# A change to a kernel

A Trainium2 kernel in raw Bass. Each change is traced through the code before it is run; then its result is given, and at the end why.

## The inputs

From the reference program:

~~~python
kernel_name = 'mk_macaron_d2_jaxref_r8_a78b52'
~~~

The reference program's inputs, by name, type and shape:

~~~text
L0_attn_x: float32 [16, 256, 128]
L0_attn_qkv_w: float32 [384, 128]
L0_attn_qkv_b: float32 [384]
L0_attn_out_w: float32 [128, 128]
L0_attn_out_b: float32 [128]
L0_ffn_wqkv: float32 [2, 128, 1536]
L0_ffn_q_scale: float32 [2, 64]
L0_ffn_k_scale: float32 [2, 64]
L0_ffn_wo: float32 [2, 512, 128]
L0_ffn_ln_g: float32 [2, 128]
L0_ffn_ln_b: float32 [2, 128]
L0_ffn_w1: float32 [2, 128, 682]
L0_ffn_b1: float32 [2, 682]
L0_ffn_w2: float32 [2, 341, 128]
L0_ffn_b2: float32 [2, 128]
L1_attn_qkv_weight: float32 [384, 128]
L1_attn_proj_weight: float32 [128, 128]
L1_attn_proj_bias: float32 [128]
L1_ffn_wr: float32 [128, 8]
L1_ffn_br: float32 [8]
L1_ffn_w1: float32 [8, 128, 512]
L1_ffn_b1: float32 [8, 512]
L1_ffn_w2: float32 [8, 512, 128]
L1_ffn_b2: float32 [8, 128]
~~~

## The kernel

This version passes the check below. Parts that the changes do not touch are left out, as marked.

~~~python
from contextlib import ExitStack
import numpy as np
# ... lines 3 to 8 stand in the diff
ACT = mybir.ActivationFunctionType
AX = mybir.AxisListType.X
SEQS, T, D = 16, 256, 128
LANES = 2
TURNS = SEQS // LANES
TILES = T // 128
P = 128
HEADS, DH, WIN = 8, 64, 64
INNER = HEADS * DH
# ... lines 18 to 24 left out
AH, ADH = 16, 8
SLOT = 32
O_TILE = (AH - 1) * (ADH + 1) + P
# ... lines 28 to 33 stand in the diff
MASKED = -1e30
LN_SET = "natural_log_exp_and_others"
LN_RATE = dict(x_in=1, mean_ready=1, centered=1, squared=1, var_ready=1, log_var=1, rstd=1, normed=1)
LAYER_RATE = dict(
    h_hi=2, h_lo=2, qk_ready=1, qk_sb=1, v_ready=1, v_sb=1, sq_sb=1, ss=1, ss_max=1, ln_ss=1, rnorm=1,
    t_cos=1, t_sin=1, t_sum=1, qk_rot=1, qkT_ready=1, qT_sb=1, kT_sb=1, q_bf=1, k_bf=1, s_ready=3, s_max=3,
# ... lines 40 to 49 left out
ATTN_RATE = LN_RATE | dict(
# ... lines 51 to 59 stand in the diff
PHASES = [("ffn", ffn_rates()), ("attn", ATTN_RATE), ("ffn", ffn_rates()),
          ("moe", MOE_RATE), ("lin", LIN_RATE), ("moe", MOE_RATE)]
def shape_constants():
# ... lines 63 to 80 left out
    eye = np.eye(P)
# ... lines 82 to 85 left out
    pos = np.arange(T)
    slopes = 0.5 ** np.arange(AH)
    qc, kc = np.zeros((P, T)), np.zeros((P, AH // 4, T))
    lo_q, lo_k = np.zeros((P, 1)), np.zeros((P, 1))
    sgn = np.where(pos < P, 1.0, -1.0)
    for s in range(4):
# ... lines 92 to 98 left out
        lo_q[r + 8:r + 16] = -1.0
# ... lines 100 to 109 stand in the diff
        at[k] = (n, n + v.shape[1])
        n += v.shape[1]
    return np.concatenate([v.astype(np.float32) for v in parts.values()], 1), at
def build(nc, io, at):
    ctx = ExitStack()
    with ctx:
        def sb(name, shape, dt=F32, on=ctx):
            return on.enter_context(nc.sbuf_tensor(name, shape, dt))
        def sem(name):
            return ctx.enter_context(nc.semaphore(name))
        lanes = range(LANES)
        R = [ctx.enter_context(nc.psum_tensor(f"psum{L}", [P, 4, 512], F32)) for L in lanes]
        X = sb("x_all", [P, SEQS, T])
        Xl = [sb(f"x{L}", [P, T]) for L in lanes]
        Y = [sb(f"y{L}", [P, T + 1]) for L in lanes]
        cen = [sb(f"centered{L}", [P, T]) for L in lanes]
# ... lines 126 to 128 left out
        work = [sb(f"work{L}", [P, 6144]) for L in lanes]
        A = [w[:, 0:2048] for w in work]
        B = [w[:, 2048:4096] for w in work]
        C = [w[:, 4096:6144] for w in work]
        sm = [sb(f"small{L}", [P, 256]) for L in lanes]
# ... lines 134 to 142 left out
        ones = sb("mean_weights", [P, P])
        one_col = sb("one_col", [P, 2])
        eps = sb("eps", [P, 1])
        half_ln = sb("half_ln", [P, 1])
        eye = sb("eye", [P, P])
# ... lines 148 to 155 left out
        slopeb = sb("slope_eye_bf", [P, AH, P], BF16)
# ... lines 157 to 163 stand in the diff
        lb_ = sb("lin_out_bias", [P, 1])
        lnb = sb("ln_b", [P, DEPTH])
        lng = sb("ln_g", [P, DEPTH])
# ... lines 167 to 175 stand in the diff
        aw_hi, aw_lo = sb("attn_w_hi", [P, AW], F32R), sb("attn_w_lo", [P, AW], F32R)
# ... lines 177 to 181 left out
        hh = [sb(f"h_hi{L}", [P, T], F32R) for L in lanes]
        hl = [sb(f"h_lo{L}", [P, T], F32R) for L in lanes]
        oh = [sb(f"o_hi{L}", [P, 4, T], F32R) for L in lanes]
        ol = [sb(f"o_lo{L}", [P, 4, T], F32R) for L in lanes]
        with ExitStack() as ffn_only:
# ... lines 187 to 189 left out
            Vw = [sb(f"v{L}", [P, TILES * HEADS * (DH + 1) + P], F32, ffn_only) for L in lanes]
# ... lines 191 to 211 stand in the diff
            base["x_out"] += 1
            rate = PHASES[ph][1]
            def value(name, k=1):
                return turn * rate[name] + (base[name] + k)
            return value
# ... lines 217 to 222 left out
            return C[L][:, (t % 4) * 512:(t % 4 + 1) * 512]
# ... lines 224 to 234 stand in the diff
            for q in range(4):
                sp.dma_start(xin[:, 8 * q:8 * q + 8, :], x_t[:, 8 * q:8 * q + 8, :]).then_inc(x_loaded, 16)
            sp.wait_ge(pads, 3)
            for l in range(DEPTH):
                sp.dma_start(raw_qkv[:, l, :], io["wqkv"][l]).then_inc(w_loaded, 16)
# ... lines 240 to 242 left out
                for g in range(2):
                    a = o2 - o1 + g * HC * P
                    sp.dma_start(r[:, a:a + HID], io["w1"][l][:, g * HID:(g + 1) * HID]).then_inc(w_loaded, 16)
                for c in range(HC):
                    n = min(P, HID - c * P)
                    a = o3 - o1 + c * P
                    sp.dma_start(r[0:n, a:a + P], io["w2"][l][c * P:c * P + n, :]).then_inc(w_loaded, 16)
# ... lines 250 to 259 stand in the diff
                sp.dma_start(out_t[:, 4 * q:4 * q + 4, :], xin[:, 4 * q:4 * q + 4, :]).then_inc(stored, 16)
            sp.wait_ge(stored, 16 * 8)
        def load_small(eng):
            n = 0
            def load(dst, src):
                nonlocal n
                n += 1
                eng.dma_start(dst, src, allow_slow_non_contiguous=True).then_inc(small_loaded, 16)
# ... lines 268 to 276 left out
            for l in range(DEPTH):
                for g in range(2):
                    for c in range(HC):
                        m = min(P, HID - c * P)
# ... lines 281 to 293 stand in the diff
# ... lines 294 to 297 left out
            pool.memset(ones[:, :], 1.0 / D).then_inc(ready, 1)
# ... lines 299 to 304 stand in the diff
            def ffn(ph):
                with pool.Fori(0, TURNS) as turn:
                    v = counter(ph, turn)
                    for l in range(DEPTH):
                        for L in lanes:
# ... lines 310 to 313 left out
                            for g in range(4):
                                for s in range(2):
                                    o_, i_ = slice(32 * s, 32 * s + 32), slice(32 - 32 * s, 64 - 32 * s)
                                    last = pool.tensor_tensor(
                                        b[:, g, :, o_], a[:, g, :, i_],
                                        t[:, g, o_].unsqueeze(1).to_broadcast([P, HEADS, 32]), ALU.mult)
# ... lines 320 to 325 stand in the diff
                act.wait_ge(S["centered"][L], v("centered", k))
                act.activation(sqr[L][:, :], cen[L][:, :], ACT.Square).then_inc(S["squared"][L], 1)
# ... lines 328 to 333 left out
            def layer_norm(v, k):
                for L in lanes:
                    ln_stages(v, k, L)
                for L in lanes:
                    ln_rstd(v, k, L)
# ... lines 339 to 388 left out
            def attn(ph):
                with act.Fori(0, TURNS) as turn:
# ... lines 391 to 398 left out
                    for t in range(AH):
                        for L in lanes:
# ... lines 401 to 403 left out
                            act.activation(APT(L, t), R[L][:, t % 3, :], ACT.Exp).then_inc(S["p_sb"][L], 1)
# ... lines 405 to 424 stand in the diff
                    act.preload_act_table_set(LN_SET)
                    layer_norm(v, 1)
                    for L in lanes:
                        act.wait_ge(S["qk_ready"][L], v("qk_ready", 1))
                        act.activation(A[L][:, 0:T], R[L][:, 0, 0:T], ACT.Relu).then_inc(S["qT_sb"][L], 1)
                        act.wait_ge(S["v_ready"][L], v("v_ready", 1))
                        act.activation(A[L][:, T:3 * T], R[L][:, 1, :], ACT.Relu).then_inc(S["v_sb"][L], 1)
            def load(dst, src):
                act.dma_start(dst, src, allow_slow_non_contiguous=True).then_inc(c_loaded, 16)
# ... lines 434 to 436 left out
            load(lo_q[:, :], const("lo_q"))
# ... lines 438 to 444 stand in the diff
# ... lines 445 to 447 left out
            act.wait_ge(ready, 6)
            act.wait_ge(xT_sb, 8)
# ... lines 450 to 458 stand in the diff
            def link(ins):
                steps[0] += 1
                ins.then_inc(chain, 1)
                dve.wait_ge(chain, steps[0])
            def split(hi, lo, src):
                link(dve.tensor_copy(hi, src))
                return dve.tensor_tensor(lo, src, hi.bitcast(F32), ALU.subtract)
# ... lines 466 to 480 left out
            for q in range(8):
# ... lines 482 to 488 stand in the diff
                link(dve.tensor_scalar(Tq[:, c, :], part("qc"), bq[:, c:c + 1], None, ALU.add))
# ... lines 490 to 509 left out
                dve.tensor_tensor(cen[L][:, :], src, R[L][:, 3, 0:T], ALU.subtract).then_inc(S["centered"][L], 1)
# ... lines 511 to 514 left out
                dve.tensor_tensor(cen[L][:, :], cen[L][:, :], rst[L][:, :], ALU.mult).then_inc(S["normed"][L], 1)
                dve.wait_ge(S["normed"][L], v("normed", k))
                dve.tensor_copy(hh[L][:, :], cen[L][:, :]).then_inc(S["h_hi"][L], 1)
# ... lines 518 to 538 left out
                            dve.tensor_copy(hh[L][:, :], Y[L][:, 0:T]).then_inc(S["h_hi"][L], 1)
# ... lines 540 to 558 left out
                            dve.tensor_tensor(C[L], C[L], B[L], ALU.add).then_inc(S["t_sum"][L], 1)
# ... lines 560 to 593 left out
                            dve.tensor_copy(mT[L][0:2 * HEADS, :], R[L][0:2 * HEADS, 2, 0:T]).then_inc(S["mT_sb"][L], 1)
# ... lines 595 to 627 left out
                            dve.tensor_copy(oh[L][:, 0:HC, :], U[L][:, :, :]).then_inc(S["u_hi"][L], 1)
# ... lines 629 to 645 left out
            def ln_front(ph, v, turn):
                x_in(v, turn)
                for L in lanes:
                    dve.wait_ge(S["x_in"][L], v("x_in"))
                    center(v, 1, L, Xl[L][:, :])
                for L in lanes:
                    normed_split(v, 1, 1, L)
            def attn(ph):
                with dve.Fori(0, TURNS) as turn:
# ... lines 655 to 711 left out
                    for L in lanes:
# ... lines 713 to 768 stand in the diff
                    ln_front(ph, v, turn)
                    for L in lanes:
                        dve.wait_ge(S["s_ready"][L], v("s_ready"))
                        dve.tensor_tensor(B[L][:, 0:P], R[L][:, 2, 0:P], block[:, :], ALU.mult).then_inc(S["m_hi"][L], 1)
# ... lines 773 to 788 left out
                    for L in lanes:
                        dve.wait_ge(S["proj_ready"][L], v("proj_ready"))
                        dve.scalar_tensor_tensor(out=X[:, turn * LANES + L, :], in0=R[L][:, 0, 0:T], scalar=lb_[:, 0:1],
                                                 in1=Xl[L][:, :], op0=ALU.add, op1=ALU.add).then_inc(S["x_out"][L], 1)
# ... lines 793 to 797 left out
# ... lines 798 to 810 stand in the diff
                    .then_inc(xo_sb, 1)
        @block_.tensor
        def _(pe):
            def three(out, w_hi, w_lo, x_hi, x_lo, first, last):
                pe.matmul(out, w_hi, x_hi, start=first, stop=False)
                pe.matmul(out, w_lo, x_hi, start=False, stop=False)
                return pe.matmul(out, w_hi, x_lo, start=False, stop=last)
            def mean(v, k, L, src):
# ... lines 819 to 823 left out
            def outer_norm(v):
                for L in lanes:
                    pe.wait_ge(S["x_in"][L], v("x_in"))
                    mean(v, 1, L, Xl[L][:, :])
                for L in lanes:
                    var(v, 1, L)
            pe.wait_ge(c_loaded, 16 * N_C)
            for q in range(8):
                if q % 2 == 0:
                    pe.wait_ge(x_loaded, 16 * 4)
                for n in range(4):
# ... lines 835 to 841 stand in the diff
# ... lines 842 to 971 left out
            def attn(ph):
                wq, wk, wv, wo = 0, 4 * P, 8 * P, 9 * P
                with pe.Fori(0, TURNS) as turn:
# ... lines 975 to 1046 left out
                    for L in lanes:
# ... lines 1048 to 1050 left out
                        last.then_inc(S["oT_ready"][L], 1)
                    for L in lanes:
                        pe.wait_ge(S["oT_lo"][L], v("oT_lo"))
# ... lines 1054 to 1106 stand in the diff
                    v = counter(ph, turn)
                    outer_norm(v)
                    for L in lanes:
                        pe.wait_ge(S["h_lo"][L], v("h_lo"))
                        three(R[L][:, 0, 0:T], lw_hi[:, wq:wq + P], lw_lo[:, wq:wq + P], hh[L][:, :], hl[L][:, :],
                              True, True).then_inc(S["qk_ready"][L], 1)
                        for t in range(TILES):
                            ts_, ws = slice(t * P, (t + 1) * P), slice(wkv, wkv + 2 * P)
# ... lines 1115 to 1134 left out
                              True, True).then_inc(S["proj_ready"][L], 1)
# ... lines 1136 to 1145 stand in the diff
                for n in range(4):
# ... lines 1147 to 1154 left out
    consts, at = shape_constants()
    w = f["L0_attn_qkv_w"].reshape(AH, 3, ADH, D)
    bias = f["L0_attn_qkv_b"].reshape(AH, 3, ADH)
# ... lines 1158 to 1164 left out
    lin_w = np.concatenate([f["L1_attn_qkv_weight"], f["L1_attn_proj_weight"]], 0).T
# ... lines 1166 to 1172 left out
        ew2=f["L1_ffn_w2"], eb2=f["L1_ffn_b2"])
    arrays = {k: np.ascontiguousarray(a) for k, a in arrays.items()}
    nc = bacc.Bacc("TRN2", target_bir_lowering=False, num_devices=1)
    io = {k: nc.dram_tensor(f"in_{k}", a.shape, F32, kind="ExternalInput").ap() for k, a in arrays.items()}
# ... lines 1177 to 1180 left out
~~~

## The check

Each version is built for the chip and then run in the instruction-level simulator with its race detector on. The run must end, and the outputs must be finite and agree with the reference within bounds. A version can fail by a data race, a semaphore race, a deadlock, NaN or inf, wrong values, a read of memory that it has not written, or a refusal by the build. The simulator fills memory that was never written with NaN and refuses most reads of bytes that still belong to an earlier tile.

## Change 1, to the kernel above

~~~diff
--- before.py
+++ after.py
@@ -3,6 +3,7 @@
 import concourse.bass as bass
 from concourse import mybir
 F32 = mybir.dt.float32
+I32 = mybir.dt.int32
 F32R = mybir.dt.float32r
 BF16 = mybir.dt.bfloat16
 ALU = mybir.AluOpType
@@ -28,6 +29,11 @@
 ROW_POS, ROW_ONE, ROW_MHI, ROW_MLO = 24, 25, 26, 27
 NE, EF = 8, 512
 EC = EF // P
+TT = SEQS * TILES
+ROWS = TT + NE - 1
+SLOTS = ROWS * P
+PAIRS = SEQS // 2
+EW = EF + EC * P + EC
 LH = 32
 LDH = D // LH
 EPS = 1e-5
@@ -51,9 +57,7 @@
     h_hi=1, h_lo=1, qk_ready=1, t_cos=2, qT_sb=2, qk_rot=2, v_ready=1, v_sb=1, s_ready=4, s_max=4, m_hi=1, m_lo=1,
     mT_ready=1, mT_sb=1, st_ready=AH, p_sb=AH, o_ready=AH, o_rec=1, o_sb=1, oT_ready=1, oT_hi=1, oT_lo=1,
     proj_ready=1, x_out=1)
-MOE_RATE = LN_RATE | dict(
-    h_hi=1, h_lo=1, qk_ready=1, ss=1, ss_max=1, t_cos=1, t_sin=1, t_sum=1, qk_rot=1, qkT_ready=1, mT_sb=1,
-    mT_ready=1, up_ready=NE, gelu_sb=NE, u_hi=NE, u_lo=NE, down_ready=NE, u_sb=NE + 1, oT_ready=1, x_out=1)
+MOE_RATE = dict(x_out=1)
 LIN_RATE = LN_RATE | dict(
     h_hi=1, h_lo=1, qk_ready=1, v_ready=1, qT_sb=1, v_sb=1, s_ready=1, m_hi=1, m_lo=1, o_ready=1,
     t_sum=1, o_rec=1, o_sb=1, oT_hi=1, oT_lo=1, proj_ready=1, x_out=1)
@@ -100,10 +104,12 @@
         lo_k[r + 16:r + 24] = -1.0
     slope_eye = np.concatenate([-2.0 * m * eye for m in slopes], 1)
     block = (p // LDH == f // LDH).astype(np.float32)
-    order = np.tile(np.arange(NE, 0, -1), (P, TILES))
+    order = np.tile(np.arange(NE, 0, -1), (P, TT))
+    before = (p < f).astype(np.float32)
+    row_no = np.tile(np.repeat(np.arange(ROWS), NE), (P, 1))
     parts = dict(rot=rot, masks=np.concatenate([st0, st1, s0, s1], 1), relu=np.concatenate([relu_pf, relu_fp], 1),
                  qc=qc, sel=sel.reshape(P, -1), slope_eye=slope_eye,
-                 eye=eye, kc=kc.reshape(P, -1), lo_q=lo_q, lo_k=lo_k, block=block, order=order,
+                 eye=eye, kc=kc.reshape(P, -1), lo_q=lo_q, lo_k=lo_k, block=block, order=order, before=before, row_no=row_no,
                  parity=np.stack([np.arange(P) < DH, np.arange(P) >= DH], 1))
     at, n = {}, 0
     for k, v in parts.items():
@@ -157,7 +163,6 @@
         lo_q, lo_k = sb("lo_q", [P, 1]), sb("lo_k", [P, 1])
         Tq, Tk = sb("q_rows", [P, 4, T]), sb("k_rows", [P, 4, T])
         block = sb("block", [P, P])
-        order = sb("order", [P, TILES, NE])
         bq, bk = sb("bias_q", [P, 4]), sb("bias_k", [P, 4])
         bv = sb("bias_v", [P, D])
         ab = sb("attn_out_bias", [P, 1])
@@ -167,9 +172,8 @@
         b1 = sb("b1", [P, DEPTH, 2 * HC])
         b2 = sb("b2", [P, DEPTH])
         wr = sb("router", [P, NE])
-        br = sb("router_bias", [P, TILES, NE])
-        eb1 = sb("expert_b1", [P, NE, EC])
-        eb2 = sb("expert_b2", [NE, D])
+        wr_eye = sb("router_eye", [P, NE + P])
+        br = sb("router_bias", [P, NE])
         AW = 4 * P * 2 + 2 * P
         LW = 4 * P
         FW = 3 * INNER + 4 * P + 2 * HC * P + HC * P
@@ -191,21 +195,55 @@
             V = [w[:, 0:TILES * HEADS * (DH + 1)].rearrange("p (t h d) -> p t h d", t=TILES, h=HEADS) for w in Vw]
             fw_hi = sb("ffn_w_hi", [P, DEPTH, FW], F32R, ffn_only)
             fw_lo = sb("ffn_w_lo", [P, DEPTH, FW], F32R, ffn_only)
-        ew_hi = sb("expert_w_hi", [P, 2, NE, EF], F32R)
-        ew_lo = sb("expert_w_lo", [P, 2, NE, EF], F32R)
+        ew = sb("expert_w", [P, NE, EW])
+        eb1 = sb("expert_b1", [P, NE, EC])
+        eb2 = sb("expert_b2", [P, NE, D])
+        order = sb("order", [P, TT, NE])
+        before = sb("rows_before", [P, P])
+        row_no = sb("row_no", [P, ROWS, NE])
+        beforeb = sb("rows_before_bf", [P, P], BF16)
+        onesb = sb("ones_bf", [P, P], BF16)
+        score = sb("scores", [P, TT, NE])
+        pick = sb("picked", [P, TT, NE])
+        pickb = sb("picked_bf", [P, TT, NE], BF16)
+        rt = [sb(f"route{n}", [P, TT, NE]) for n in range(3)]
+        top = sb("top", [P, TT])
+        posf = sb("position_f", [P, TT])
+        pos = sb("position", [P, TT], I32)
+        ecount = sb("expert_counts", [P, 8, NE])
+        eint = sb("expert_counts_int", [P, NE], I32)
+        row_ge = sb("row_ge", [P, ROWS, NE])
+        rowf = sb("row_expert_f", [P, ROWS])
+        rowe = sb("row_expert", [P, ROWS], I32)
+        hrows = work[1][:, 0:TT * D].rearrange("p (t d) -> p t d", d=D)
+        mh = [work[0][:, 1024 + 512 * n:1536 + 512 * n] for n in range(2)]
+        mq = [work[0][:, 2048 + 512 * n:2560 + 512 * n] for n in range(2)]
+        wbuf = [work[0][:, 3072 + EW * n:3072 + EW * (n + 1)] for n in range(2)]
+        xtile = [sb(f"tile_x{n}", [P, D]) for n in range(4)]
+        xT = [sb(f"tile_xT{n}", [P, P]) for n in range(2)]
+        gT = [sb(f"tile_g{n}", [P, EC, P]) for n in range(2)]
+        yrow = [sb(f"tile_y{n}", [P, D]) for n in range(2)]
         lw_hi, lw_lo = sb("lin_w_hi", [P, LW], F32R), sb("lin_w_lo", [P, LW], F32R)
         o1, o2, o3 = 3 * INNER, 3 * INNER + 4 * P, 3 * INNER + 4 * P + 2 * HC * P
         xin = work[0][:, 0:4096].rearrange("p (n d) -> p n d", d=D)
         raw_qkv = work[1][:, 0:2 * o1].rearrange("p (l n) -> p l n", l=2)
         raw_rest = [work[0][:, 4096:4096 + FW - o1], work[1][:, 2 * o1:2 * o1 + FW - o1]]
-        raw_lin = work[0][:, NE * EF:NE * EF + LW]
+        raw_lin = work[0][:, 0:LW]
         part = lambda name: stage[:, at[name][0]:at[name][1]]
-        raw_e = [work[L][:, 0:NE * EF].rearrange("p (e f) -> p e f", e=NE) for L in lanes]
+        Wb = [ew[:, :, 0:EF], ew[:, :, EF:EF + EC * P], ew[:, :, EF + EC * P:EW]]
+        bank = lambda n: R[n // 4][:, n % 4, :]
         S = {name: [sem(f"{name}{L}") for L in lanes] for name in sorted(set().union(*[r for _, r in PHASES]))}
         x_loaded, w_loaded, small_loaded, c_loaded = sem("x_loaded"), sem("w_loaded"), sem("small_loaded"), sem("c_loaded")
         pads, ready, xT_ready, xT_sb = sem("pads"), sem("ready"), sem("xT_ready"), sem("xT_sb")
         lbw, fold, chain = sem("lbw"), sem("fold"), sem("chain")
-        ew_loaded, ew_split = sem("ew_loaded"), sem("ew_split")
+        lw_loaded, lw_split, ew_loaded = sem("lw_loaded"), sem("lw_split"), sem("ew_loaded")
+        m_mean, m_cen, m_sq, m_var, m_log, m_rstd, m_h = [sem(f"moe_{n}") for n in
+            ("mean", "centered", "squared", "var", "log", "rstd", "normed")]
+        m_routed, m_score, m_rows, m_pick, m_rank, m_pos = [sem(f"moe_{n}") for n in
+            ("routed", "score", "rows", "pick", "rank", "pos")]
+        m_scattered, m_xin, m_xt, m_xT, m_w, m_up, m_g = [sem(f"moe_{n}") for n in
+            ("scattered", "tile_in", "tile_t", "tile_T", "tile_w", "up", "gelu")]
+        m_down, m_y, m_yout, m_back, m_yT = [sem(f"moe_{n}") for n in ("down", "y", "y_out", "back", "y_T")]
         xo_ready, xo_sb, stored = sem("xo_ready"), sem("xo_sb"), sem("stored")
         def counter(ph, turn):
             base = {n: sum(r.get(n, 0) for _, r in PHASES[:ph]) * TURNS for n in S}
@@ -224,11 +262,14 @@
         def AV(L):
             return Vw[L][:, 0:TILES * AH * (ADH + 1)]\
                 .rearrange("p (t h d) -> p t h d", t=TILES, h=AH)
-        def EG(L):
-            return A[L][:, 0:EC * T].rearrange("p (c t) -> p c t", c=EC)
+        def const(name):
+            return io["consts"][:, at[name][0]:at[name][1]]
         block_ = ctx.enter_context(nc.Block())
-        N_C = 8 + 12
-        N_SMALL = 26
+        N_C = 7 + 12
+        N_SMALL = 23
+        N_ZERO = 2
+        h_sorted = nc.dram_tensor("h_sorted", (SLOTS, D), F32).ap()
+        y_sorted = nc.dram_tensor("y_sorted", (SLOTS, D), F32).ap()
         @block_.sync
         def _(sp):
             x_t = io["x"].rearrange("b (n p) d -> p (b n) d", p=P)
@@ -250,10 +291,34 @@
             for L in lanes:
                 v = counter(3, 0)
                 sp.wait_ge(S["x_out"][L], v("x_out", 0))
-            sp.dma_start(raw_e[0], io["ew1"].rearrange("e h f -> h e f")).then_inc(ew_loaded, 16)
-            sp.dma_start(raw_e[1].rearrange("p e (c n) -> p e c n", c=EC),
-                         io["ew2"].rearrange("e (c p) n -> p e c n", p=P)).then_inc(ew_loaded, 16)
-            sp.dma_start(raw_lin, io["lin_w"]).then_inc(ew_loaded, 16)
+            sp.dma_start(raw_lin, io["lin_w"]).then_inc(lw_loaded, 16)
+            sp.dma_start(order[:, :, :].rearrange("p t e -> p (t e)"), const("order")).then_inc(lw_loaded, 16)
+            sp.dma_start(before[:, :], const("before")).then_inc(lw_loaded, 16)
+            sp.dma_start(row_no[:, :, :].rearrange("p r e -> p (r e)"), const("row_no")).then_inc(lw_loaded, 16)
+            sp.dma_start(Wb[0], io["ew1"].rearrange("e h f -> h e f")).then_inc(ew_loaded, 16)
+            for e in range(NE):
+                sp.dma_start(Wb[1][:, e, :].rearrange("p (c n) -> p c n", c=EC),
+                             io["ew2"][e].rearrange("(c p) n -> p c n", p=P)).then_inc(ew_loaded, 16)
+            sp.dma_start(eb1[:, :, :], io["eb1"].rearrange("e (c p) -> p e c", p=P), allow_slow_non_contiguous=True)                .then_inc(ew_loaded, 16)
+            sp.dma_start(eb2[:, :, :].rearrange("p e d -> p (e d)"),
+                         io["eb2"].rearrange("e d -> (e d)").partition_broadcast(P)).then_inc(ew_loaded, 16)
+            def moe(n):
+                for j in range(ROWS):
+                    i = n * ROWS + j
+                    if j == 0:
+                        sp.wait_ge(m_scattered, 16 * TT * (n + 1))
+                    if i >= 4:
+                        sp.wait_ge(m_xt, i - 3)
+                    sp.dma_start(xtile[i % 4][:, :], h_sorted[j * P:(j + 1) * P, :]).then_inc(m_xin, 16)
+                    if j >= 3:
+                        sp.wait_ge(m_y, i - 2)
+                        sp.dma_start(y_sorted[(j - 3) * P:(j - 2) * P, :], yrow[(i - 3) % 2][:, :]).then_inc(m_yout, 16)
+                for j in range(ROWS - 3, ROWS):
+                    i = n * ROWS + j
+                    sp.wait_ge(m_y, i + 1)
+                    sp.dma_start(y_sorted[j * P:(j + 1) * P, :], yrow[i % 2][:, :]).then_inc(m_yout, 16)
+            moe(0)
+            moe(1)
             out_t = io["out"].rearrange("b (n p) d -> p (b n) d", p=P)
             for q in range(8):
                 sp.wait_ge(xo_sb, q + 1)
@@ -281,13 +346,8 @@
                         load(b1[0:m, l, g * HC + c:g * HC + c + 1],
                              io["b1"][l, g * HID + c * P:g * HID + c * P + m].rearrange("(p a) -> p a", a=1))
             load(wr[:, :], io["wr"])
-            load(br[:, 0, :], io["br"].partition_broadcast(P))
-            load(br[:, 1, :], io["br"].partition_broadcast(P))
-            load(eb1[:, :, :], io["eb1"].rearrange("e (c p) -> p e c", p=P))
-            load(eb2[:, :], io["eb2"])
+            load(br[:, :], io["br"].partition_broadcast(P))
             assert n == N_SMALL, n
-        def const(name):
-            return io["consts"][:, at[name][0]:at[name][1]]
         @block_.gpsimd
         def _(pool):
             for l in range(DEPTH):
@@ -299,6 +359,11 @@
             pool.memset(one_col[:, :], 1.0).then_inc(ready, 1)
             pool.memset(eps[:, :], EPS).then_inc(ready, 1)
             pool.memset(half_ln[:, :], float(8.0 * np.log(2.0))).then_inc(ready, 1)
+            pool.wait_ge(ready, 4)
+            some = lambda n: ones[:, :].unsqueeze(1).to_broadcast([P, n, D])
+            pool.dma_start(h_sorted[0:TT * P, :].rearrange("(t p) d -> p t d", p=P), some(TT)).then_inc(small_loaded, 16)
+            pool.dma_start(h_sorted[TT * P:SLOTS, :].rearrange("(t p) d -> p t d", p=P), some(NE - 1))\
+                .then_inc(small_loaded, 16)
             for L in lanes:
                 pool.memset(Y[L][:, :], 0.0).then_inc(S["x_out"][L], 1)
                 pool.memset(Vw[L][:, :], 1.0).then_inc(ready, 1)
@@ -320,6 +385,20 @@
                             last.then_inc(S["t_sin"][L], 1)
             ffn(0)
             ffn(2)
+            def moe(n):
+                pool.wait_ge(m_rows, PAIRS * (n + 1))
+                pool.wait_ge(m_pos, n + 1)
+                for t in range(TT):
+                    pool.indirect_dma_start(out=h_sorted, out_offset=bass.IndirectOffsetOnAxis(ap=pos[:, t:t + 1], axis=0),
+                                            in_=hrows[:, t, :], in_offset=None).then_inc(m_scattered, 16)
+                pool.wait_ge(m_scattered, 16 * TT * (n + 1))
+                pool.wait_ge(m_yout, 16 * ROWS * (n + 1))
+                for t in range(TT):
+                    pool.indirect_dma_start(out=hrows[:, t, :], out_offset=None, in_=y_sorted,
+                                            in_offset=bass.IndirectOffsetOnAxis(ap=pos[:, t:t + 1], axis=0))\
+                        .then_inc(m_back, 16)
+            moe(0)
+            moe(1)
         @block_.scalar
         def _(act):
             def ln_stages(v, k, L, src_free=None):
@@ -405,20 +484,36 @@
                     for L in lanes:
                         act.wait_ge(S["oT_ready"][L], v("oT_ready", 1))
                         act.activation(hh[L][:, :], R[L][:, 0, 0:T], ACT.Copy).then_inc(S["oT_hi"][L], 1)
-            def moe(ph):
-                with act.Fori(0, TURNS) as turn:
-                    v = counter(ph, turn)
-                    act.preload_act_table_set(LN_SET)
-                    layer_norm(v, 1)
-                    for e in range(NE):
-                        for L in lanes:
-                            act.wait_ge(S["up_ready"][L], v("up_ready", e + 1))
-                            if e:
-                                act.wait_ge(S["u_lo"][L], v("u_lo", e))
-                            for c in range(EC):
-                                last = act.activation(EG(L)[:, c, :], R[L][:, c // 2, (c % 2) * T:(c % 2 + 1) * T],
-                                                      ACT.Gelu, bias=eb1[:, e, c:c + 1])
-                            last.then_inc(S["gelu_sb"][L], 1)
+            def moe(n):
+                act.preload_act_table_set(LN_SET)
+                for k in range(PAIRS + 1):
+                    if k < PAIRS:
+                        i = n * PAIRS + k
+                        act.wait_ge(m_cen, i + 1)
+                        act.activation(mq[i % 2][:, :], mh[i % 2][:, :], ACT.Square).then_inc(m_sq, 1)
+                    if k >= 1:
+                        i = n * PAIRS + k - 1
+                        act.wait_ge(m_routed, i + 1)
+                        for b in range(2):
+                            last = act.activation(hrows[:, 4 * (k - 1) + 2 * b:4 * (k - 1) + 2 * b + 2, :],
+                                                  bank(4 + 2 * (i % 2) + b)[:, 0:2 * (NE + P)]
+                                                  .rearrange("p (t d) -> p t d", t=2)[:, :, NE:NE + P], ACT.Copy)
+                        last.then_inc(m_rows, 1)
+                    if k < PAIRS:
+                        i = n * PAIRS + k
+                        act.wait_ge(m_var, i + 1)
+                        act.activation(mq[i % 2][:, :], bank(2 + i % 2), ACT.Ln, bias=eps[:, 0:1]).then_inc(m_log, 1)
+                        act.wait_ge(m_log, i + 1)
+                        act.activation(mq[i % 2][:, :], mq[i % 2][:, :], ACT.Exp, scale=-0.5).then_inc(m_rstd, 1)
+                for j in range(ROWS):
+                    i = n * ROWS + j
+                    act.wait_ge(m_up, i + 1)
+                    if i >= 2:
+                        act.wait_ge(m_down, i - 1)
+                    for c in range(EC):
+                        last = act.activation(gT[i % 2][:, c, :], bank(2 + i % 2)[:, c * P:(c + 1) * P], ACT.Gelu,
+                                              bias=wbuf[i % 2][:, EF + EC * P + c:EF + EC * P + c + 1])
+                    last.then_inc(m_g, 1)
             def lin(ph):
                 with act.Fori(0, TURNS) as turn:
                     v = counter(ph, turn)
@@ -438,7 +533,6 @@
             load(lo_k[:, :], const("lo_k"))
             load(block[:, :], const("block"))
             load(parity[:, :], const("parity"))
-            load(order[:, :, :].rearrange("p t e -> p (t e)"), const("order"))
             for l in range(DEPTH):
                 for g, name in enumerate(("q_scale", "k_scale")):
                     load(scl[:, l, g, 0, :], io[name][l].partition_broadcast(P))
@@ -450,9 +544,9 @@
             ffn(0)
             attn(1)
             ffn(2)
-            moe(3)
+            moe(0)
             lin(4)
-            moe(5)
+            moe(1)
         @block_.vector
         def _(dve):
             steps = [0]
@@ -482,7 +576,9 @@
                 dve.wait_ge(xT_ready, q + 1)
                 dve.tensor_copy(X[:, 2 * q:2 * q + 2, :].rearrange("p s t -> p (s t)"), R[q // 4][:, q % 4, :])\
                     .then_inc(xT_sb, 1)
-            dve.wait_ge(small_loaded, 16 * N_SMALL)
+            dve.wait_ge(small_loaded, 16 * (N_SMALL + N_ZERO))
+            link(dve.tensor_copy(wr_eye[:, 0:NE], wr[:, :]))
+            link(dve.tensor_copy(wr_eye[:, NE:NE + P], eye[:, :]))
             link(split(aw_hi[:, :], aw_lo[:, :], raw_small[:, :]))
             link(dve.tensor_scalar(bq[:, :], bq[:, :], float(ADH) ** -0.5, None, ALU.mult))
             for c in range(4):
@@ -713,56 +809,101 @@
                         dve.wait_ge(S["proj_ready"][L], v("proj_ready"))
                         dve.scalar_tensor_tensor(out=X[:, turn * LANES + L, :], in0=R[L][:, 1, 0:T], scalar=ab[:, 0:1],
                                                  in1=Xl[L][:, :], op0=ALU.add, op1=ALU.add).then_inc(S["x_out"][L], 1)
-            def moe(ph):
-                with dve.Fori(0, TURNS) as turn:
-                    v = counter(ph, turn)
-                    ln_front(ph, v, turn)
-                    for L in lanes:
-                        s3 = lambda a: sm[L][:, a:a + TILES * NE].rearrange("p (t e) -> p t e", t=TILES)
-                        bc = lambda a: sm[L][:, a:a + TILES].unsqueeze(2).to_broadcast([P, TILES, NE])
-                        dve.wait_ge(S["qk_ready"][L], v("qk_ready"))
-                        dve.tensor_tensor(s3(0), R[L][:, 3, 0:TILES * NE].rearrange("p (t e) -> p t e", t=TILES),
-                                          br[:, :, :], ALU.add).then_inc(S["ss"][L], 1)
-                        dve.wait_ge(S["ss"][L], v("ss"))
-                        dve.tensor_reduce(sm[L][:, 16:18], s3(0), AX, ALU.max).then_inc(S["ss_max"][L], 1)
-                        dve.wait_ge(S["ss_max"][L], v("ss_max"))
-                        dve.tensor_tensor(s3(32), s3(0), bc(16), ALU.is_ge).then_inc(S["t_cos"][L], 1)
-                        dve.wait_ge(S["t_cos"][L], v("t_cos"))
-                        dve.tensor_tensor(s3(48), s3(32), order[:, :, :], ALU.mult).then_inc(S["t_sin"][L], 1)
-                        dve.wait_ge(S["t_sin"][L], v("t_sin"))
-                        dve.tensor_reduce(sm[L][:, 18:20], s3(48), AX, ALU.max).then_inc(S["t_sum"][L], 1)
-                        dve.wait_ge(S["t_sum"][L], v("t_sum"))
-                        dve.tensor_tensor(s3(64), s3(48), bc(18), ALU.is_ge).then_inc(S["qk_rot"][L], 1)
-                    for L in lanes:
-                        dve.wait_ge(S["qkT_ready"][L], v("qkT_ready"))
-                        dve.tensor_copy(B[L][0:NE, 0:T], R[L][0:NE, 3, T:2 * T]).then_inc(S["mT_sb"][L], 1)
-                    for L in lanes:
-                        dve.wait_ge(S["mT_ready"][L], v("mT_ready"))
-                        dve.tensor_copy(B[L][:, T:2 * T], R[L][:, 3, 0:T]).then_inc(S["u_sb"][L], 1)
-                    for e in range(NE):
-                        for L in lanes:
-                            dve.wait_ge(S["gelu_sb"][L], v("gelu_sb", e + 1))
-                            if e:
-                                dve.wait_ge(S["down_ready"][L], v("down_ready", e))
-                            dve.tensor_copy(oh[L][:, :, :], EG(L)).then_inc(S["u_hi"][L], 1)
-                            dve.wait_ge(S["u_hi"][L], v("u_hi", e + 1))
-                            dve.tensor_tensor(ol[L][:, :, :], EG(L), oh[L][:, :, :].bitcast(F32), ALU.subtract)\
-                                .then_inc(S["u_lo"][L], 1)
-                        for L in lanes:
-                            dve.wait_ge(S["down_ready"][L], v("down_ready", e + 1))
-                            dve.wait_ge(S["u_sb"][L], v("u_sb", e + 1))
-                            for t in range(TILES):
-                                acc = B[L][:, T + t * P:T + (t + 1) * P]
-                                last = dve.scalar_tensor_tensor(
-                                    out=acc, in0=R[L][:, 2, t * P:(t + 1) * P],
-                                    scalar=sm[L][:, 64 + t * NE + e:65 + t * NE + e], in1=acc,
-                                    op0=ALU.mult, op1=ALU.add)
-                            last.then_inc(S["u_sb"][L], 1)
-                    for L in lanes:
-                        dve.wait_ge(S["oT_ready"][L], v("oT_ready"))
-                        dve.scalar_tensor_tensor(out=X[:, turn * LANES + L, :], in0=R[L][:, 3, 0:T], scalar=0.5,
-                                                 in1=Xl[L][:, :], op0=ALU.mult, op1=ALU.add)\
-                            .then_inc(S["x_out"][L], 1)
+            def moe(n):
+                for L in lanes:
+                    v = counter(3 + 2 * n, 0)
+                    dve.wait_ge(S["x_out"][L], v("x_out", 0))
+                for k in range(PAIRS + 2):
+                    if k < PAIRS:
+                        i = n * PAIRS + k
+                        dve.wait_ge(m_mean, i + 1)
+                        if i >= 2:
+                            dve.wait_ge(m_routed, i - 1)
+                        dve.tensor_tensor(mh[i % 2][:, :], X[:, 2 * k:2 * k + 2, :].rearrange("p s t -> p (s t)"),
+                                          bank(i % 2), ALU.subtract).then_inc(m_cen, 1)
+                    if 1 <= k <= PAIRS:
+                        i = n * PAIRS + k - 1
+                        dve.wait_ge(m_rstd, i + 1)
+                        dve.tensor_tensor(mh[i % 2][:, :], mh[i % 2][:, :], mq[i % 2][:, :], ALU.mult).then_inc(m_h, 1)
+                    if k >= 2:
+                        i = n * PAIRS + k - 2
+                        dve.wait_ge(m_rows, i + 1)
+                        for b in range(2):
+                            t0 = 4 * (k - 2) + 2 * b
+                            last = dve.tensor_tensor(score[:, t0:t0 + 2, :],
+                                                     bank(4 + 2 * (i % 2) + b)[:, 0:2 * (NE + P)]
+                                                     .rearrange("p (t d) -> p t d", t=2)[:, :, 0:NE],
+                                                     br[:, :].unsqueeze(1).to_broadcast([P, 2, NE]), ALU.add)
+                        last.then_inc(m_score, 1)
+                dve.wait_ge(m_score, PAIRS * (n + 1))
+                every = lambda a: a.unsqueeze(2).to_broadcast([P, TT, NE])
+                link(dve.tensor_reduce(top[:, :], score[:, :, :], AX, ALU.max))
+                link(dve.tensor_tensor(pick[:, :, :], score[:, :, :], every(top[:, :]), ALU.is_ge))
+                link(dve.tensor_tensor(score[:, :, :], pick[:, :, :], order[:, :, :], ALU.mult))
+                link(dve.tensor_reduce(top[:, :], score[:, :, :], AX, ALU.max))
+                link(dve.tensor_tensor(pick[:, :, :], score[:, :, :], every(top[:, :]), ALU.is_ge))
+                dve.tensor_copy(pickb[:, :, :], pick[:, :, :]).then_inc(m_pick, 1)
+                dve.wait_ge(m_rank, n + 1)
+                by_e = lambda a: a.rearrange("p (t e) -> p e t", e=NE)
+                count = rt[0][:, :, :].rearrange("p t e -> p (t e)").rearrange("p (e t) -> p e t", e=NE)
+                upto = rt[1][:, :, :].rearrange("p t e -> p (t e)").rearrange("p (e t) -> p e t", e=NE)
+                flat = lambda a: a[:, :, :].rearrange("p t e -> p (t e)")
+                link(dve.tensor_copy(count, by_e(bank(1)[:, 0:TT * NE])))
+                link(dve.tensor_tensor_scan(flat(rt[1]), flat(rt[0]), flat(rt[0]), 0.0, ALU.add, ALU.bypass))
+                link(dve.tensor_tensor(flat(rt[0]), flat(rt[1]), flat(rt[0]), ALU.subtract))
+                end, begin, num, pad, pend, pbeg, shift, _ = [ecount[:, q, :] for q in range(8)]
+                link(dve.memset(ecount[:, :, :], 0.0))
+                link(dve.tensor_copy(end, upto[:, :, TT - 1]))
+                link(dve.tensor_copy(begin[:, 1:NE], end[:, 0:NE - 1]))
+                link(dve.tensor_tensor(num, end, begin, ALU.subtract))
+                link(dve.tensor_scalar(eint[:, :], num, float(P - 1), None, ALU.add))
+                link(dve.tensor_scalar(eint[:, :], eint[:, :], 7, None, ALU.arith_shift_right))
+                link(dve.tensor_copy(pad, eint[:, :]))
+                link(dve.tensor_tensor_scan(pend, pad, pad, 0.0, ALU.add, ALU.bypass))
+                link(dve.tensor_tensor(pbeg, pend, pad, ALU.subtract))
+                link(dve.scalar_tensor_tensor(out=shift, in0=pbeg, scalar=float(P), in1=begin, op0=ALU.mult,
+                                              op1=ALU.subtract))
+                link(dve.tensor_tensor(count, count, shift.unsqueeze(2).to_broadcast([P, NE, TT]), ALU.add))
+                by_t = flat(rt[0]).rearrange("p (e t) -> p t e", e=NE)
+                link(dve.tensor_tensor(rt[2][:, :, :], bank(0)[:, 0:TT * NE].rearrange("p (t e) -> p t e", e=NE), by_t,
+                                       ALU.add))
+                link(dve.tensor_tensor(rt[2][:, :, :], rt[2][:, :, :], pick[:, :, :], ALU.mult))
+                link(dve.tensor_reduce(posf[:, :], rt[2][:, :, :], AX, ALU.add))
+                dve.tensor_copy(pos[:, :], posf[:, :]).then_inc(m_pos, 1)
+                over = row_ge[:, :, :]
+                link(dve.tensor_tensor(over, row_no[:, :, :], pend.unsqueeze(1).to_broadcast([P, ROWS, NE]), ALU.is_ge))
+                link(dve.tensor_reduce(rowf[:, :], over, AX, ALU.add))
+                link(dve.tensor_scalar(rowe[:, :], rowf[:, :], float(NE - 1), None, ALU.min))
+                def weights(j):
+                    i = n * ROWS + j
+                    if i >= 2:
+                        dve.wait_ge(m_down, i - 1)
+                    e = dve.value_load(rowe[0:1, j:j + 1], min_val=0, max_val=NE - 1)
+                    dve.tensor_copy(wbuf[i % 2][:, :], ew[:, bass.ds(e, 1), :].rearrange("p a n -> p (a n)"))\
+                        .then_inc(m_w, 1)
+                    return e
+                chosen = {0: weights(0)}
+                for k in range(ROWS + 1):
+                    if k < ROWS:
+                        i = n * ROWS + k
+                        dve.wait_ge(m_xt, i + 1)
+                        if i >= 2:
+                            dve.wait_ge(m_up, i - 1)
+                        dve.tensor_copy(xT[i % 2][:, :], bank(i % 2)[:, 0:P]).then_inc(m_xT, 1)
+                    if k >= 1:
+                        i = n * ROWS + k - 1
+                        dve.wait_ge(m_down, i + 1)
+                        if i >= 2:
+                            dve.wait_ge(m_yout, 16 * (i - 1))
+                        dve.tensor_tensor(yrow[i % 2][:, :], bank(4 + i % 2)[:, 0:P],
+                                          eb2[:, bass.ds(chosen[k - 1], 1), :].rearrange("p a d -> p (a d)"), ALU.add)\
+                            .then_inc(m_y, 1)
+                    if k + 1 < ROWS:
+                        chosen[k + 1] = weights(k + 1)
+                for s in range(SEQS):
+                    dve.wait_ge(m_yT, n * SEQS + s + 1)
+                    dve.scalar_tensor_tensor(out=X[:, s, :], in0=bank(s % 4)[:, 0:T], scalar=0.5, in1=X[:, s, :],
+                                             op0=ALU.mult, op1=ALU.add).then_inc(S["x_out"][s % LANES], 1)
             def lin(ph):
                 with dve.Fori(0, TURNS) as turn:
                     v = counter(ph, turn)
@@ -798,13 +939,15 @@
             for L in lanes:
                 link(dve.memset(Vw[L][:, :], 1.0))
             ffn(2)
-            dve.wait_ge(ew_loaded, 48)
-            for w in range(2):
-                link(split(ew_hi[:, w], ew_lo[:, w], raw_e[w]))
-            split(lw_hi[:, :], lw_lo[:, :], raw_lin).then_inc(ew_split, 1)
-            moe(3)
+            dve.wait_ge(lw_loaded, 64)
+            link(dve.tensor_copy(beforeb[:, :], before[:, :]))
+            link(dve.memset(onesb[:, :], 1.0))
+            dve.wait_ge(ew_loaded, 16 * (NE + 3))
+            link(dve.tensor_copy(Wb[2], eb1[:, :, :]))
+            split(lw_hi[:, :], lw_lo[:, :], raw_lin).then_inc(lw_split, 1)
+            moe(0)
             lin(4)
-            moe(5)
+            moe(1)
             for q in range(8):
                 dve.wait_ge(xo_ready, q + 1)
                 dve.tensor_copy(xin[:, 4 * q:4 * q + 4, :].rearrange("p n d -> p (n d)"), R[q // 4][:, q % 4, :])\
@@ -835,7 +978,7 @@
                     last = pe.transpose(R[q // 4][:, q % 4, n * P:(n + 1) * P], xin[:, 4 * q + n, :], eye[:, :])
                 last.then_inc(xT_ready, 1)
             pe.wait_ge(w_loaded, 16 * 7 * DEPTH)
-            pe.wait_ge(small_loaded, 16 * N_SMALL)
+            pe.wait_ge(small_loaded, 16 * (N_SMALL + N_ZERO))
             pe.wait_ge(xT_sb, 8)
             for l in range(DEPTH):
                 for c in range(2 * HC):
@@ -1054,53 +1197,72 @@
                         ws = slice(wo, wo + P)
                         three(R[L][:, 1, 0:T], aw_hi[:, ws], aw_lo[:, ws], hh[L][:, :], hl[L][:, :], True, True)\
                             .then_inc(S["proj_ready"][L], 1)
-            def moe(ph):
-                with pe.Fori(0, TURNS) as turn:
-                    v = counter(ph, turn)
-                    outer_norm(v)
-                    for L in lanes:
-                        pe.wait_ge(S["h_lo"][L], v("h_lo"))
-                        for t in range(TILES):
-                            last = pe.matmul(R[L][:, 3, t * NE:(t + 1) * NE], cen[L][:, t * P:(t + 1) * P], wr[:, :],
-                                             start=True, stop=True)
-                        last.then_inc(S["qk_ready"][L], 1)
-                    for L in lanes:
-                        pe.wait_ge(S["qk_rot"][L], v("qk_rot"))
-                        for t in range(TILES):
-                            a = 64 + t * NE
-                            last = pe.transpose(R[L][0:NE, 3, T + t * P:T + (t + 1) * P], sm[L][:, a:a + NE], eye[:, :])
-                        last.then_inc(S["qkT_ready"][L], 1)
-                    for L in lanes:
-                        pe.wait_ge(S["mT_sb"][L], v("mT_sb"))
-                        for t in range(TILES):
-                            last = pe.matmul(R[L][:, 3, t * P:(t + 1) * P], B[L][0:NE, t * P:(t + 1) * P], eb2[:, :],
-                                             start=True, stop=True)
-                        last.then_inc(S["mT_ready"][L], 1)
-                    for e in range(NE + 1):
-                        for L in lanes:
-                            if e < NE:
-                                if e:
-                                    pe.wait_ge(S["gelu_sb"][L], v("gelu_sb", e))
-                                for c in range(EC):
-                                    ws = slice(c * P, (c + 1) * P)
-                                    last = three(R[L][:, c // 2, (c % 2) * T:(c % 2 + 1) * T], ew_hi[:, 0, e, ws],
-                                                 ew_lo[:, 0, e, ws], hh[L][:, :], hl[L][:, :], True, True)
-                                last.then_inc(S["up_ready"][L], 1)
-                        for L in lanes:
-                            if e:
-                                pe.wait_ge(S["u_lo"][L], v("u_lo", e))
-                                pe.wait_ge(S["u_sb"][L], v("u_sb", e))
-                                for t in range(TILES):
-                                    for c in range(EC):
-                                        ws, ts_ = slice(c * P, (c + 1) * P), slice(t * P, (t + 1) * P)
-                                        last = three(R[L][:, 2, ts_], oh[L][:, c, ts_], ol[L][:, c, ts_],
-                                                     ew_hi[:, 1, e - 1, ws], ew_lo[:, 1, e - 1, ws], c == 0, c == EC - 1)
-                                last.then_inc(S["down_ready"][L], 1)
-                    for L in lanes:
-                        pe.wait_ge(S["u_sb"][L], v("u_sb", NE + 1))
-                        for t in range(TILES):
-                            last = pe.transpose(R[L][:, 3, t * P:(t + 1) * P], B[L][:, T + t * P:T + (t + 1) * P], eye[:, :])
-                        last.then_inc(S["oT_ready"][L], 1)
+            def moe(n):
+                for L in lanes:
+                    v = counter(3 + 2 * n, 0)
+                    pe.wait_ge(S["x_out"][L], v("x_out", 0))
+                for k in range(PAIRS + 2):
+                    if k < PAIRS:
+                        i = n * PAIRS + k
+                        if i >= 2:
+                            pe.wait_ge(m_cen, i - 1)
+                        pe.matmul(bank(i % 2), ones[:, :], X[:, 2 * k:2 * k + 2, :].rearrange("p s t -> p (s t)"),
+                                  start=True, stop=True).then_inc(m_mean, 1)
+                    if 1 <= k <= PAIRS:
+                        i = n * PAIRS + k - 1
+                        pe.wait_ge(m_sq, i + 1)
+                        if i >= 2:
+                            pe.wait_ge(m_log, i - 1)
+                        pe.matmul(bank(2 + i % 2), ones[:, :], mq[i % 2][:, :], start=True, stop=True).then_inc(m_var, 1)
+                    if k >= 2:
+                        i = n * PAIRS + k - 2
+                        pe.wait_ge(m_h, i + 1)
+                        if i >= 2:
+                            pe.wait_ge(m_score, i - 1)
+                        for t in range(4):
+                            o = (t % 2) * (NE + P)
+                            last = pe.matmul(bank(4 + 2 * (i % 2) + t // 2)[:, o:o + NE + P],
+                                             mh[i % 2][:, t * P:(t + 1) * P], wr_eye[:, :], start=True, stop=True)
+                        last.then_inc(m_routed, 1)
+                pe.wait_ge(m_pick, n + 1)
+                pk = pickb[:, :, :].rearrange("p t e -> p (t e)")
+                pe.matmul(bank(0)[:, 0:TT * NE], beforeb[:, :], pk, start=True, stop=True)
+                pe.matmul(bank(1)[:, 0:TT * NE], onesb[:, :], pk, start=True, stop=True).then_inc(m_rank, 1)
+                pe.wait_ge(m_pos, n + 1)
+                for k in range(ROWS + 2):
+                    if k < ROWS:
+                        i = n * ROWS + k
+                        pe.wait_ge(m_xin, 16 * (i + 1))
+                        if i >= 2:
+                            pe.wait_ge(m_xT, i - 1)
+                        pe.transpose(bank(i % 2)[:, 0:P], xtile[i % 4][:, :], eye[:, :]).then_inc(m_xt, 1)
+                    if k >= 2:
+                        i = n * ROWS + k - 2
+                        pe.wait_ge(m_g, i + 1)
+                        if i >= 2:
+                            pe.wait_ge(m_y, i - 1)
+                        for c in range(EC):
+                            last = pe.matmul(bank(4 + i % 2)[:, 0:P], gT[i % 2][:, c, :],
+                                             wbuf[i % 2][:, EF + c * P:EF + (c + 1) * P], start=c == 0, stop=c == EC - 1)
+                        last.then_inc(m_down, 1)
+                    if 1 <= k <= ROWS:
+                        i = n * ROWS + k - 1
+                        pe.wait_ge(m_xT, i + 1)
+                        pe.wait_ge(m_w, i + 1)
+                        if i >= 2:
+                            pe.wait_ge(m_g, i - 1)
+                        for c in range(EC):
+                            last = pe.matmul(bank(2 + i % 2)[:, c * P:(c + 1) * P], wbuf[i % 2][:, c * P:(c + 1) * P],
+                                             xT[i % 2][:, :], start=True, stop=True)
+                        last.then_inc(m_up, 1)
+                for s in range(SEQS):
+                    i = n * SEQS + s
+                    pe.wait_ge(m_back, 16 * (n * TT + TILES * (s + 1)))
+                    if s >= 4:
+                        pe.wait_ge(S["x_out"][s % LANES], counter(3 + 2 * n, (s - 4) // LANES)("x_out", 1))
+                    for t in range(TILES):
+                        last = pe.transpose(bank(s % 4)[:, t * P:(t + 1) * P], hrows[:, TILES * s + t, :], eye[:, :])
+                    last.then_inc(m_yT, 1)
             def lin(ph):
                 wq, wkv, wp = 0, P, 3 * P
                 with pe.Fori(0, TURNS) as turn:
@@ -1136,10 +1298,10 @@
             ffn(0)
             attn(1)
             ffn(2)
-            pe.wait_ge(ew_split, 1)
-            moe(3)
+            pe.wait_ge(lw_split, 1)
+            moe(0)
             lin(4)
-            moe(5)
+            moe(1)
             for L in lanes:
                 pe.wait_ge(S["x_out"][L], counter(len(PHASES) - 1, TURNS)("x_out", 0))
             for q in range(8):
~~~

### Trace

1. Hunks in order.
 - Constants: `I32`, `TT`=32, `ROWS`=39, `SLOTS`=4992, `PAIRS`=8, `EW`=1028; `MOE_RATE` keeps only `x_out=1`.
 - Host constants: `order` widened to 256 columns, new `before`, `row_no` (312 columns).
 - SBUF: `ew_hi/ew_lo` replaced by `ew`, routing buffers, `xtile` x4, `xT`, `gT`, `yrow` x2, views `hrows`, `mh`, `mq`, `wbuf` of `work`; new single semaphores `m_*`, `lw_*`.
 - DRAM scratch `h_sorted`, `y_sorted`, filled or written by DMA.
 - Sync: new loads, `moe(n)` streams tiles in and out.
 - GpSimd: fill from `ones`, scatters, gathers. Scalar, vector, tensor: `moe` unrolled over 8 pairs, then 39 rows, then, on vector and tensor, 16 sequences.
 - Wait targets: `small_loaded` gets `+ N_ZERO`, `ew_split` becomes `lw_split`.

2. Load counts. `lw_loaded` gets 4 DMAs and is awaited at 64. `ew_loaded` gets 1+8+1+1=11 and is awaited at 16*(8+3)=176. `N_SMALL` goes 26 to 23 with the `eb1` and `eb2` loads removed and two `br` loads merged into one (the `br` load stays), so 26-3=23. `N_C` loses `order`: 20 to 19. GpSimd has added exactly four `ready` increments before `wait_ge(ready, 4)`. The waits on loads are on totals, and all agree.

3. Space and overlays. The old split weights took 2*2*8*512*4 = 65536 bytes. `ew` takes 32896; `gT` and `eb2` 4096 each, `rt` 3072, `xtile` 2048, the others about 10 KiB. The region shrinks. It reuses FFN storage; sync writes it only after both lanes' `x_out` of phase 2, which closes the FFN readers. In `work[0]`, `raw_lin` 0:512, `mh` 1024:2048, `mq` 2048:3072, `wbuf` 3072:5128 are disjoint and below 6144. The size of `stage` is in a line left out.

4. Normalisation pipeline. Does centering pair 2 overwrite `mh[0]` early? Vector waits `m_routed` >= 1, so the tensor engine has read pair 0. `mq[0]` is rewritten by Square 2 after `m_cen` 3, which follows `m_routed` 1, which follows `m_h` 1. Banks 0/1 wait on `m_cen`, 2/3 on `m_log`, 4..7 on `m_score`, itself after `m_rows`. The scalar wait for routed(k-1) is served at tensor trip k+1, whose needs are cen(k-1), square(k), log(k-2), h(k-1), score(k-3): all earlier. Last trip: routed(7) at k=9 follows h(7) at vector k=8. No cycle.

5. Routing arithmetic. The rank matmul counts p < m; the scan over (e, t) less itself gives starts; `shift` = 128*pbeg - begin. Padded tiles are at most 32+7=39, so slots stay below 4992. `row_no >= pend` summed gives the expert of each row. Values are below 2^24. `order` 8..1 picks one winner on ties. Every vector step goes through `link`. The result looks right.

6. Written before read. Are padding slots of `h_sorted` NaN? GpSimd fills 32+7 blocks from the buffer `ones` (1.0 / D), and vector waits for both fills through `small_loaded`; scatters follow `m_rows`, hence the fills. `y_sorted` gets all 39 tiles before gathers (`m_yout` 16*39*(n+1)).

7. Row pipeline deadlock. Vector y(k-1) needs down(k-1) at tensor trip k+1, which needs gelu(k-1), up(k-1) at trip k, and weights(k-1) issued at vector trip k-2. It needs stores 0..k-3, which sync issues by j=k after y(k-3). At the end down(38) is at tensor k=40 and vector k=39 waits for it; sync drains the last three stores after y(36), y(37) and y(38), the first of them ahead of y(38). It ends.
 `wbuf[i % 2]` is rewritten after `m_down` i-1, so down(i-2) and its gelu are finished. The x_out count for 16 sequences is 8 per lane, matching the rate.

8. Tile loads. Does `pe.wait_ge(m_xin, 16 * (i + 1))` identify load i? Sync issues `xtile[0]`, `xtile[1]`, `xtile[2]`, `xtile[3]` with one semaphore. For i=0,1,2 there is no wait between them at all (j < 3, i < 4). All of j=0..2 are in flight together, each adding 16. The tensor engine's first wait is `m_xin` >= 16. The Trainium skill (DMA: Bandwidth & Descriptors) says a DMA increments from up to 16 engines that finish independently, and that with two in flight on one semaphore a wait can pass before the earlier one has landed. Fifteen engines of load 0 and one of load 1 give 16, and `xtile[0]` is then read with one share missing. Does anything order the loads? Both are on the sync queue, and the same page says same-queue DMAs are not completion ordered. The later guard `sp.wait_ge(m_xt, i - 3)` leaves four loads outstanding, so a middle trip i=20 has the same overlap. No line closes this.

9. Stores. `dve.wait_ge(m_yout, 16 * (i - 1))` for i=2 wants store 0. Store 1 is issued at j=4 after `m_y` 2, with no wait for store 0. Both can be outstanding on `m_yout`, so 16 may mix them and `yrow[0]` may be overwritten while store 0 still reads it. The same ambiguity.

10. Gathers. GpSimd issues 32 gathers back to back on `m_back`; tensor waits at 16*(n*32 + 2*(s+1)). At s=0 the target 32 can be met by shares of later gathers while `hrows[:, 0, :]` is not full. Again an intermediate count over in-flight DMAs.

11. Comparison with printed waits of the passing code: `x_loaded` is awaited at 16*4 for every even q, although the loop reads tiles piecewise; `stored` at 16*8, `w_loaded` at 16*7*DEPTH, `ew_loaded` at 48. Those wait for full totals, so no increment can substitute for another. The three new waits differ in exactly this. Scatter and final `m_yout` waits in GpSimd are totals of their phase and unambiguous.

12. Weighing. Normalisation, routing and slot arithmetic close, and no cycle appears. The ambiguous waits on `m_xin`, `m_yout` and `m_back` stand; `m_xin` comes first in the run and needs no unusual schedule, since three loads are issued without a wait. Data races on `xtile` would be its consequence, but the wait itself is the object a semaphore check reports. Residual doubt lies in how finely the detector models DMA increments and in the register-indexed operands. The forecast is a semaphore race, first at the tile loads.

Verdict before the run: it fails with a semaphore race (chance of passing: 24 in 100).

### Result

The version failed with a semaphore race.

~~~text
SemaphoreRace: PE (I-8254) waits for semaphore $232 moe_tile_in >= 16, which can be met by SP (I-89) (incremented it to 16) and also by SP (I-92) (incremented it to 64): on hardware the wait may pass after either.
~~~

## Trying a fix

Step 8 found it: PE (I-8254) waits for `moe_tile_in` >= 16, with SP (I-89), the first load, and SP (I-92), which reaches 64, outstanding together. Steps 9 and 10 name the same slip. Loads and stores need one semaphore per buffer; gathers need their full total.

~~~diff
--- before.py
+++ after.py
@@ -242,7 +242,9 @@
         m_routed, m_score, m_rows, m_pick, m_rank, m_pos = [sem(f"moe_{n}") for n in
             ("routed", "score", "rows", "pick", "rank", "pos")]
-        m_scattered, m_xin, m_xt, m_xT, m_w, m_up, m_g = [sem(f"moe_{n}") for n in
-            ("scattered", "tile_in", "tile_t", "tile_T", "tile_w", "up", "gelu")]
-        m_down, m_y, m_yout, m_back, m_yT = [sem(f"moe_{n}") for n in ("down", "y", "y_out", "back", "y_T")]
+        m_scattered, m_xt, m_xT, m_w, m_up, m_g = [sem(f"moe_{n}") for n in
+            ("scattered", "tile_t", "tile_T", "tile_w", "up", "gelu")]
+        m_down, m_y, m_back, m_yT = [sem(f"moe_{n}") for n in ("down", "y", "back", "y_T")]
+        m_xin = [sem(f"moe_tile_in{n}") for n in range(4)]
+        m_yout = [sem(f"moe_y_out{n}") for n in range(2)]
         xo_ready, xo_sb, stored = sem("xo_ready"), sem("xo_sb"), sem("stored")
         def counter(ph, turn):
@@ -310,12 +312,13 @@
                     if i >= 4:
                         sp.wait_ge(m_xt, i - 3)
-                    sp.dma_start(xtile[i % 4][:, :], h_sorted[j * P:(j + 1) * P, :]).then_inc(m_xin, 16)
+                    sp.dma_start(xtile[i % 4][:, :], h_sorted[j * P:(j + 1) * P, :]).then_inc(m_xin[i % 4], 16)
                     if j >= 3:
                         sp.wait_ge(m_y, i - 2)
-                        sp.dma_start(y_sorted[(j - 3) * P:(j - 2) * P, :], yrow[(i - 3) % 2][:, :]).then_inc(m_yout, 16)
+                        sp.dma_start(y_sorted[(j - 3) * P:(j - 2) * P, :], yrow[(i - 3) % 2][:, :])\
+                            .then_inc(m_yout[(i - 3) % 2], 16)
                 for j in range(ROWS - 3, ROWS):
                     i = n * ROWS + j
                     sp.wait_ge(m_y, i + 1)
-                    sp.dma_start(y_sorted[j * P:(j + 1) * P, :], yrow[i % 2][:, :]).then_inc(m_yout, 16)
+                    sp.dma_start(y_sorted[j * P:(j + 1) * P, :], yrow[i % 2][:, :]).then_inc(m_yout[i % 2], 16)
             moe(0)
             moe(1)
@@ -393,5 +396,6 @@
                                             in_=hrows[:, t, :], in_offset=None).then_inc(m_scattered, 16)
                 pool.wait_ge(m_scattered, 16 * TT * (n + 1))
-                pool.wait_ge(m_yout, 16 * ROWS * (n + 1))
+                for s in range(2):
+                    pool.wait_ge(m_yout[s], 16 * ((ROWS * (n + 1) + 1 - s) // 2))
                 for t in range(TT):
                     pool.indirect_dma_start(out=hrows[:, t, :], out_offset=None, in_=y_sorted,
@@ -895,5 +899,5 @@
                         dve.wait_ge(m_down, i + 1)
                         if i >= 2:
-                            dve.wait_ge(m_yout, 16 * (i - 1))
+                            dve.wait_ge(m_yout[i % 2], 16 * (i // 2))
                         dve.tensor_tensor(yrow[i % 2][:, :], bank(4 + i % 2)[:, 0:P],
                                           eb2[:, bass.ds(chosen[k - 1], 1), :].rearrange("p a d -> p (a d)"), ALU.add)\
@@ -1233,5 +1237,5 @@
                     if k < ROWS:
                         i = n * ROWS + k
-                        pe.wait_ge(m_xin, 16 * (i + 1))
+                        pe.wait_ge(m_xin[i % 4], 16 * (i // 4 + 1))
                         if i >= 2:
                             pe.wait_ge(m_xT, i - 1)
@@ -1258,5 +1262,5 @@
                 for s in range(SEQS):
                     i = n * SEQS + s
-                    pe.wait_ge(m_back, 16 * (n * TT + TILES * (s + 1)))
+                    pe.wait_ge(m_back, 16 * TT * (n + 1))
                     if s >= 4:
                         pe.wait_ge(S["x_out"][s % LANES], counter(3 + 2 * n, (s - 4) // LANES)("x_out", 1))
~~~

Load i follows transpose i-4, hence the wait on the previous load of its semaphore; store i follows the vector wait for store i-2. The store totals are 20 and 19 after the first phase, then 39 each. The gathers are awaited as a whole. Four semaphores are added, with $232 already in use, so the limit is near. A race on the scatters or on register-indexed operands could still be hidden. Chance of passing: 77 in 100.

The patched version passed the check.

The pass confirms per-buffer semaphores for loads and stores, with store totals 20 and 19, then 39 each; it was not run on a chip. No run tested the store and gather hunks alone. The try's "gathers need their full total" is too strong: a semaphore per group, awaited at that group's total, would do. Waiting for all 32 adds order and gives up overlapping later gathers with the first transposes.

## Why change 1 failed

The rule is that a wait may rely on a count only if no increment it did not count can stand in for one it did. The DMA page of the Trainium skill gives the ground: engines finish independently, so shares of a later load can fill the count. A chip could therefore transpose a partly loaded `xtile[0]`; this was not run. Before the change no tile was streamed this way: the printed DMA waits were for whole totals.

The trace in hindsight. The forecast was right, by the true cause; step 8 decided it. Step 12 says "three loads are issued without a wait"; four are, since load 3 precedes the `m_y` wait, and 64 in the message agrees. Step 8 says that the guard "leaves four loads outstanding" at a middle trip; it overlooks the `m_y` wait of the trip before. Within a phase, from j=4 on, load i follows y(i-4), hence down(i-4), which the tensor engine issues after transpose i-2. So loads i-1 and i can be outstanding there, which still leaves the count ambiguous. Step 5 says "Every vector step goes through `link`"; the copies into `pickb` and `pos` do not, and carry `m_pick` and `m_pos` instead. The result settles that the detector objects to a wait that overlapping DMA increments can meet in more than one way. The message does not name the waits of steps 9 and 10; the patched version has neither ambiguity. Its pass also removes the doubt about the register-indexed operands for this check. The size of `stage` in step 3 rested on a left-out line.

To carry over. When a change streams DMAs through several buffers, count how many can be in flight on each semaphore at every wait. A wait for a partial total is safe when every increment it does not count is ordered after the wait, or after the increments it does count. Where neither holds, add that order, use one semaphore per in-flight slot, or wait for the total of the whole group.
